# A change to a kernel

A Trainium2 kernel in Tile for eight cores. Each change is traced through the code before it is run; then its result is given, and at the end why.

## The inputs

From the reference program:

~~~python
kernel_name = 'mk_adaln_d1_jaxref_r8_7c14a1'
~~~

The reference program's inputs, by name, type and shape, before any split over the cores:

~~~text
L0_attn_x: bfloat16 [8, 512, 128]
L0_attn_A: bfloat16 [64, 64]
L0_attn_Bw: bfloat16 [64, 128]
L0_attn_Bb: bfloat16 [64]
L0_attn_Cw: bfloat16 [128, 64]
L0_attn_Cb: bfloat16 [128]
L0_attn_Dw: bfloat16 [128, 128]
L0_attn_Db: bfloat16 [128]
L0_attn_W_ih: bfloat16 [384, 128]
L0_attn_b_ih: bfloat16 [384]
L0_attn_W_hh: bfloat16 [384, 128]
L0_attn_b_hh: bfloat16 [384]
L0_attn_proj_w: bfloat16 [128, 128]
L0_attn_proj_b: bfloat16 [128]
L0_attn_gate_w: bfloat16 [2, 128]
L0_attn_gate_b: bfloat16 [2]
L0_ffn_gate_w: bfloat16 [8, 128]
L0_ffn_w1: bfloat16 [8, 128, 512]
L0_ffn_b1: bfloat16 [8, 512]
L0_ffn_w2: bfloat16 [8, 512, 128]
L0_ffn_b2: bfloat16 [8, 128]
L0_c: bfloat16 [8, 128]
L0_wmod: bfloat16 [128, 768]
~~~

## The kernel

This version passes the check below.

~~~python
from contextlib import ExitStack
from concourse import mybir
import concourse.bass as bass
from concourse.masks import make_identity
F32 = mybir.dt.float32
BF = mybir.dt.bfloat16
F16 = mybir.dt.float16
I32 = mybir.dt.int32
AF = mybir.ActivationFunctionType
ALU = mybir.AluOpType
AX = mybir.AxisListType
ET = mybir.EngineType
CORES = ("core_a", "core_b", "hbm")
T = 512
D = 128
NG = 12
WU = 56
C = 8
NJ = 32
TOL_G = 2.0 ** -3.5
TOL_S = 2.0 ** -4
def input_shard_spec():
    return {"L0_attn_x": (CORES, None, None), "L0_c": (CORES, None)}
def kernel(tc, ins, outs):
    nc = tc.nc
    out = outs[0]
    g = lambda n: ins["L0_attn_" + n]
    te, ve, se, gp, sy = nc.tensor, nc.vector, nc.scalar, nc.gpsimd, nc.sync
    with ExitStack() as ctx:
        cp = ctx.enter_context(tc.tile_pool(name="const", bufs=1))
        wk = ctx.enter_context(tc.tile_pool(name="work", bufs=2))
        pp = ctx.enter_context(tc.tile_pool(name="psum", bufs=1, space=bass.MemoryType.PSUM))
        def bank(tag, shape, dt=F32):
            return pp.tile(shape, dt, name=tag, tag=tag)
        def toks(i, off=0):
            lo = off + 256 * (i // 2) + i % 2
            return slice(lo, lo + 255, 2)
        def load(eng, name, shape, src):
            t = cp.tile(shape, BF, name=name)
            dst = t[:].rearrange("p (a b) d -> p a (b d)", b=2) if name == "x" else t[:]
            eng.dma_start(out=dst, in_=src)
            return t
        order = tc.manual_schedule(engines={ET.PE, ET.Activation, ET.DVE, ET.Pool})
        order.__enter__()
        zer = cp.tile([128, 4, 128], F16, name="zer")
        ve.memset(zer[:], 0.0)
        eps = cp.tile([128, 1], F32, name="eps")
        ve.memset(eps[:], 1e-5)
        x = load(sy, "x", [128, 4, D], ins["L0_attn_x"][0].rearrange("(a p b) d -> p a b d", p=128, b=2).rearrange("p a b d -> p a (b d)"))
        wmod = load(gp, "wmod", [128, 768], ins["L0_wmod"][:, :])
        wih = load(se, "wih", [128, 3, D], g("W_ih")[:, :].rearrange("(c p) d -> p c d", p=128))
        ccol = load(sy, "ccol", [128, 1], ins["L0_c"][0].unsqueeze(1))
        se.preload_act_table_set("natural_log_exp_and_others")
        whh = load(se, "whh", [128, 3, D], g("W_hh")[:, :].rearrange("(c p) d -> p c d", p=128))
        bih = load(sy, "bih", [1, 384], g("b_ih")[:].unsqueeze(0))
        bhh = load(sy, "bhh", [1, 384], g("b_hh")[:].unsqueeze(0))
        sBw = load(sy, "sBw", [64, D], g("Bw")[:, :])
        sA = load(sy, "sA", [64, 2, 64], g("A")[:, :].unsqueeze(1).to_broadcast([64, 2, 64]))
        bbr = load(sy, "bbr", [1, 2, 64], g("Bb")[:].unsqueeze(0).unsqueeze(0).to_broadcast([1, 2, 64]))
        idb = cp.tile([128, 128], BF, name="idb")
        make_identity(nc, idb[:])
        sDw = load(sy, "sDw", [128, D], g("Dw")[:, :])
        sPw = load(sy, "sPw", [128, D], g("proj_w")[:, :])
        sCw = load(sy, "sCw", [128, 2, 64], g("Cw")[:, :].unsqueeze(1).to_broadcast([128, 2, 64]))
        sgw = load(sy, "sgw", [2, D], g("gate_w")[:, :])
        cbr = load(sy, "cbr", [1, D], g("Cb")[:].unsqueeze(0))
        dbr = load(sy, "dbr", [1, D], g("Db")[:].unsqueeze(0))
        pbr = load(sy, "pbr", [1, D], g("proj_b")[:].unsqueeze(0))
        gbr = load(sy, "gbr", [1, 2], g("gate_b")[:].unsqueeze(0))
        fgw = load(sy, "fgw", [8, D], ins["L0_ffn_gate_w"][:, :])
        b1r = load(sy, "b1r", [32, D], ins["L0_ffn_b1"][:, :].rearrange("e (c p) -> (e c) p", p=128))
        b2r = load(sy, "b2r", [8, D], ins["L0_ffn_b2"][:, :])
        w2 = load(sy, "w2", [128, 32, D], ins["L0_ffn_w2"][:, :, :].rearrange("e (c p) h -> p (e c) h", p=128))
        w1 = load(sy, "w1", [128, 8, 512], ins["L0_ffn_w1"][:, :, :].rearrange("e h f -> h e f"))
        ones = cp.tile([1, D], BF, name="ones")
        gp.memset(ones[:], 1.0)
        half = cp.tile([1, 1], BF, name="half")
        gp.memset(half[:], 0.5)
        idh = cp.tile([128, 128], F16, name="idh")
        gp.tensor_copy(idh[:], idb[:])
        atb = cp.tile([128, 128], BF, name="atb")
        gp.memset(atb[:], 0.0)
        bxp = cp.tile([128, WU + 256], F16, name="bxp")
        G = [cp.tile([128, T + 2], F16, name=f"G{i}") for i in range(2)]
        for t_ in G:
            gp.memset(t_[:, 0:2], 0.0)
        GL = G[(NG - 1) % 2]
        INJ = cp.tile([128, 4, 4, 128], F16, name="INJ")
        nw = cp.tile([128, 192], F16, name="nw")
        idf = cp.tile([128, 128], F32, name="idf")
        w8 = cp.tile([128, 8], F32, name="w8")
        oneb = cp.tile([128, 1], BF, name="oneb")
        nid = nw[:, 64:192]
        gp.memset(nw[:], 0.0)
        gp.tensor_scalar(nid, idh[:], -1.0, None, ALU.mult)
        gp.tensor_copy(idf[:], idb[:])
        gp.memset(oneb[:], 1.0)
        zt = [[cp.tile([128, 130], F16, name=f"z{j}_{q}") for q in range(2)] for j in range(4)]
        hT = cp.tile([128, T], F16, name="hT")
        wihT = cp.tile([128, 3, D], BF, name="wihT")
        whhT = cp.tile([128, 3, D], BF, name="whhT")
        bwT = cp.tile([128, 64], BF, name="bwT")
        oW = cp.tile([128, 3, D], F16, name="oW")
        cwT, dwT, pwT = oW[:, 0, :], oW[:, 1, :], oW[:, 2, :]
        gwT = cp.tile([128, 2], BF, name="gwT")
        fb_ = cp.tile([128, 40], F32, name="fb_")
        fgT, b1T = fb_[:, 0:8], fb_[:, 8:40]
        modc = cp.tile([128, 4], F32, name="modc")
        bcol = cp.tile([128, 7], F32, name="bcol")
        gab = cp.tile([128, 2, D], F32, name="gab")
        gaB, gbB = gab[:, 0, :], gab[:, 1, :]
        gx = cp.tile([128, 4, 2], F32, name="gx")
        ybr = cp.tile([1, 2, D], F16, name="ybr")
        w2g = cp.tile([128, 32, D], BF, name="w2g")
        b2g = cp.tile([8, D], F16, name="b2g")
        S = cp.tile([128, 256], F16, name="S")
        Sw = cp.tile([128, NJ], F16, name="Sw")
        Shi = cp.tile([128, 256], BF, name="Shi")
        Slo = cp.tile([128, 256], BF, name="Slo")
        st = cp.tile([128, 4, 6], F32, name="st")
        mv = cp.tile([128, 4, 2], F32, name="mv")
        sd = cp.tile([128, 4], F32, name="sd")
        rs = cp.tile([128, 4], F32, name="rs")
        xn = cp.tile([128, 4, D], F16, name="xn")
        csb = cp.tile([128, 128], F16, name="csb")
        cc_ = cp.tile([128, 3], F32, name="cc_")
        def keep_clock(n, tag="X3"):
            warm = bank(tag, [128, 512])
            for _ in range(n):
                te.matmul(warm[:], zer[:, 0, :], zer[:].rearrange("p a b -> p (a b)"), start=True, stop=True)
        keep_clock(6)
        wtp = bank("ZA", [128, 3, D], BF)
        for k in range(3):
            te.transpose(wtp[:, k, :], wih[:, k, :], idb[:])
        keep_clock(1)
        wtq = bank("s0", [128, 3, D], BF)
        for k in range(3):
            te.transpose(wtq[:, k, :], whh[:, k, :], idb[:])
        keep_clock(1)
        for i in range(4):
            ve.bn_stats(st[:, i, :], x[:, i, :])
        ve.tensor_scalar(cc_[:, 0:1], ccol[:], -80.0, None, ALU.max)
        for i in range(4):
            ve.bn_aggr(mv[:, i, :], st[:, i, :])
        se.activation(cc_[:, 1:2], cc_[:, 0:1], AF.Exp, scale=-1.0)
        se.activation(sd[:], mv[:, :, 1], AF.Ln, bias=eps[:])
        ve.tensor_copy(wihT[:, 0:2, :], wtp[:, 0:2, :])
        ve.tensor_scalar(cc_[:, 1:2], cc_[:, 1:2], 1.0, None, ALU.add)
        ve.tensor_copy(wihT[:, 2, :], wtp[:, 2, :])
        ve.reciprocal(cc_[:, 2:3], cc_[:, 1:2])
        ve.tensor_scalar(csb[:], ccol[:].to_broadcast([128, 128]), cc_[:, 2:3], None, ALU.mult)
        se.activation(rs[:], sd[:], AF.Exp, scale=-0.5)
        se.preload_act_table_set("silu_and_others")
        mcp = bank("X0", [128, 16])
        for k, j in enumerate((1, 0, 4, 3)):
            te.matmul(mcp[:, k:k + 1], wmod[:, j * D:(j + 1) * D], csb[:, 0:1], start=True, stop=True)
        mbp = bank("X2", [128, 256])
        te.matmul(mbp[:, 0:128], csb[:], wmod[:, 256:384], start=True, stop=True)
        te.matmul(mbp[:, 128:256], csb[:], wmod[:, 640:768], start=True, stop=True)
        xtp = [bank(z_, [128, 256], F16) for z_ in ("ZB", "ZA")]
        for i in (3, 0, 1, 2):
            (gp if i == 3 else ve).tensor_scalar(xn[:, i, :], x[:, i, :], mv[:, i, 0:1], rs[:, i:i + 1], ALU.subtract, ALU.mult)
        for i in (0, 1, 2, 3):
            te.transpose(xtp[i // 2][:, i % 2 * D:(i % 2 + 1) * D], xn[:, i, :], idh[:])
        ve.tensor_scalar(modc[:, 0:4:2], mcp[:, 0:4:2], 1.0, None, ALU.add)
        ve.tensor_copy(modc[:, 1:4:2], mcp[:, 1:4:2])
        for j in range(4):
            for q in range(2):
                gp.memset(zt[j][q][:, 0:2], 0.0)
        for e in range(8):
            gp.memset(w8[:, e:e + 1], float(8 - e))
        mcq = bank("X1", [128, 16])
        one_, hf_ = ones[:, 0:1], half[:, 0:1]
        col = lambda row, q: row[:, q * D:(q + 1) * D]
        for k, (rows, wt) in enumerate((
                ((col(bih, 0), col(bhh, 0)), one_), ((col(bih, 1), col(bhh, 1)), one_), ((col(bih, 2),), one_),
                ((col(bhh, 2),), hf_), ((bbr[:].rearrange("o a b -> o (a b)"),), one_),
                ((col(bih, 0), col(bhh, 0)), hf_), ((col(bih, 1), col(bhh, 1)), hf_))):
            for m, row in enumerate(rows):
                te.matmul(mcq[:, k:k + 1], row, wt, start=m == 0, stop=m == len(rows) - 1)
        stp = bank("s1", [128, 128], BF)
        te.transpose(stp[:, 64:128], sBw[:], idb[0:64, 0:64])
        te.transpose(stp[:, 0:64], sA[:].rearrange("m a k -> m (a k)"), idb[0:64, 0:64])
        keep_clock(1)
        ile = lambda ap: ap.rearrange("d (q p) -> d p q", q=2)
        two = lambda ap: ap.rearrange("d (p q) -> d p q", q=2)
        ve.tensor_scalar(two(hT[:, 0:256]), ile(xtp[0][:]), modc[:, 0:1], modc[:, 1:2], ALU.mult, ALU.add)
        se.activation(two(hT[:, 256:512]), ile(xtp[1][:]), AF.Identity, bias=modc[:, 1:2], scale=modc[:, 0:1])
        se.copy(whhT[:, 0:2, :], wtq[:, 0:2, :])
        se.copy(bcol[:], mcq[:, 0:7])
        ve.tensor_copy(bwT[:], stp[:, 64:128])
        ve.tensor_copy(atb[0:64, 0:64], stp[0:64, 0:64])
        ve.tensor_copy(atb[64:128, 64:128], stp[64:128, 0:64])
        ve.tensor_scalar(whhT[:, 2, :], wtq[:, 2, :], 0.5, None, ALU.mult)
        for j in range(3):
            gp.tensor_copy(INJ[:, j, 0, :], bcol[:, 3:4].to_broadcast([128, 128]))
        sg = cp.tile([128, 256], F32, name="sg")
        ab = cp.tile([128, 256], F32, name="ab")
        mbs = cp.tile([128, 256], F32, name="mbs")
        state = [None]
        step_no = [-WU]
        live = {}
        last = []
        def ssm_pe():
            s = step_no[0]
            if s >= C:
                return
            if "ssm" not in live:
                live["ssm"] = bank("s1", [128, 2, NJ])
            p = live["ssm"][:, s % 2, :]
            i0 = WU + s
            te.matmul(p, idh[:], bxp[:, i0:i0 + 8 * (NJ - 1) + 1:8], start=True, stop=state[0] is None)
            if state[0] is not None:
                te.matmul(p, atb[:], state[0], start=False, stop=True)
            live["p"] = p
        def ssm_act():
            s = step_no[0]
            if s >= C:
                return
            step_no[0] += 1
            if s >= 0:
                o = S[:, s:s + 8 * (NJ - 1) + 1:8]
            elif s == -1:
                o = Sw[:]
            else:
                o = wk.tile([128, NJ], F16, name="ss")[:]
            last.append(se.activation(o, live["p"], AF.Silu))
            state[0] = o
        first = cp.tile([128, 2, 4, 128], F16, name="first")
        X = {}
        Z = [bank(z_, [128, 4, 128]) for z_ in ("ZA", "ZB")]
        U = {}
        NU = 4 * NG
        def unit(u):
            if u not in U:
                j = u % 4
                U[u] = {q: wk.tile([128, 128], F16, name=f"{q}{j}")[:] for q in ("tr", "tz", "zc", "pm", "nn")}
                U[u]["z"] = zt[j][(u // 4) % 2]
                if u < 4:
                    U[u]["tr"], U[u]["tz"] = first[:, 0, u, :], first[:, 1, u, :]
            return U[u]
        def zr(u, q):
            return Z[(u + 1 + q) % 2][:, 2 * ((u % 4) // 2) + q, :]
        def pe_inj(u):
            if 4 <= u < NU:
                if u % 4 not in X:
                    X[u % 4] = bank(f"X{u % 4}", [128, 2, 128])
                te.matmul(X[u % 4][:], idh[:], INJ[:, u % 4, 0:2, :], start=True, stop=False, skip_group_check=True)
        def keep_warm(u, n):
            for _ in range(n):
                te.matmul(X[u % 4][:], zer[:, 0, :], zer[:, 0:2, :], start=False, stop=False, skip_group_check=True)
        def pe_w(u):
            if 4 <= u < NU:
                k, j = u // 4, u % 4
                hp = G[(k - 1) % 2][:, 128 * j + 1:128 * j + 129]
                te.matmul(X[j][:, 1, :], whhT[:, 0, :], hp, start=False, stop=False, skip_group_check=True)
                te.matmul(X[j][:, 0, :], whhT[:, 2, :], hp, start=False, stop=True, skip_group_check=True)
        def pe_wz(u):
            if 4 <= u < NU:
                k, j = u // 4, u % 4
                hp = G[(k - 1) % 2][:, 128 * j + 1:128 * j + 129]
                te.matmul(zr(u, 0), idh[:], INJ[:, j, 2, :], start=True, stop=False, skip_group_check=True)
                te.matmul(zr(u, 0), whhT[:, 1, :], hp, start=False, stop=True, skip_group_check=True)
        def act_r(u):
            if 4 <= u < NU:
                j, t_ = u % 4, unit(u)
                se.activation(t_["tr"], X[j][:, 1, :], AF.Tanh, scale=0.5)
        def act_z(u):
            if 4 <= u < NU:
                j, t_ = u % 4, unit(u)
                se.activation(t_["tz"], zr(u, 0), AF.Tanh, scale=0.5)
        def pool_zc(u):
            if 0 <= u < NU:
                gp.tensor_scalar(unit(u)["zc"], unit(u)["tz"], -0.5, 0.5, ALU.mult, ALU.add)
        def pool_zz(u):
            if 0 <= u < NU:
                gp.tensor_scalar(unit(u)["z"][:, 2:130], unit(u)["tz"], 0.5, 0.5, ALU.mult, ALU.add)
        def dve_pm(u):
            if 4 <= u < NU:
                j, t_ = u % 4, unit(u)
                ve.scalar_tensor_tensor(t_["pm"], t_["tr"], 1.0, X[j][:, 0, :], ALU.add, ALU.mult)
            elif u < 4:
                ve.tensor_scalar(unit(u)["pm"], unit(u)["tr"], 1.0, bcol[:, 3:4], ALU.add, ALU.mult)
        def pe_injn(u):
            if 0 <= u < NU:
                te.matmul(zr(u, 1), idh[:], INJ[:, u % 4, 3, :], start=True, stop=False, skip_group_check=True)
        def pe_pm(u):
            if 0 <= u < NU:
                te.matmul(zr(u, 1), idh[:], unit(u)["pm"], start=False, stop=True, skip_group_check=True)
        def act_n(u):
            if 0 <= u < NU:
                last.append(se.activation(unit(u)["nn"], zr(u, 1), AF.Tanh))
        def dve_b(u):
            if 0 <= u:
                t_, lo = unit(u), 128 * (u % 4)
                ve.tensor_tensor(G[(u // 4) % 2][:, lo + 2:lo + 130], t_["zc"], t_["nn"], ALU.mult)
        def dve_scan(u):
            if 0 <= u:
                g_ = G[(u // 4) % 2][:, 128 * (u % 4) + 1:128 * (u % 4) + 130]
                ve.tensor_tensor_scan(g_, unit(u)["z"][:, 1:130], g_, 0.0, ALU.mult, ALU.add)
        flag = cp.tile([1, 1], I32, name="flag")
        def okays():
            ve.tensor_scalar(okb[:], okt[:], 1.0, None, ALU.is_le)
        def decide():
            tot = bank("X1", [1, 1])
            for q in range(3):
                live["tot"] = te.matmul(tot[:], okb[:, q:q + 1], oneb[:], start=q == 0, stop=q == 2)
            last.append(se.copy(flag[:], tot[:]))
        extra = {}
        def later(n, f):
            extra.setdefault(n, []).append(f)
        gt = cp.tile([128, 4, 2], F32, name="gt")
        cpb = cp.tile([1, 2, D], F32, name="cpb")
        def prep(n):
            if n == 2:
                tw = live["tw"] = bank("s0", [128, 512], BF)
                te.transpose(tw[:, 384:386], sgw[:], idb[0:2, 0:2])
                te.transpose(tw[:, 0:128], sCw[:].rearrange("f a s -> f (a s)"), idb[:])
                gp.tensor_scalar(sg[:], mbs[:], 0.0, 2.0, ALU.is_ge, ALU.mult)
            elif n == 3:
                te.transpose(live["tw"][:, 128:256], sDw[:], idb[:])
                te.transpose(live["tw"][:, 256:384], sPw[:], idb[:])
                te.transpose(live["tw"][:, 386:394], fgw[:], idb[0:8, 0:8])
                te.transpose(live["tw"][:, 394:426], b1r[:], idb[0:32, 0:32])
            elif n == 4:
                ve.tensor_copy(gwT[:], live["tw"][:, 384:386])
                gp.tensor_scalar(sg[:], sg[:], -1.0, None, ALU.add)
            elif n == 7:
                gp.tensor_tensor(ab[:], mbs[:], sg[:], ALU.mult)
            elif n == 6:
                ve.tensor_copy(fb_[:], live["tw"][:, 386:426])
            elif n == 9:
                gp.tensor_scalar(ab[:], ab[:], 0.25, None, ALU.max)
            elif n == 12:
                gp.tensor_tensor(gab[:].rearrange("p a d -> p (a d)"), ab[:], sg[:], ALU.mult)
            elif 14 <= n < 17:
                q = n - 14
                ve.tensor_tensor(oW[:, q, :], live["tw"][:, q * D:(q + 1) * D], gaB, ALU.mult)
                if n == 16:
                    gp.tensor_tensor(cpb[:, 0, :], cbr[:], dbr[:], ALU.add)
            elif n == 18:
                p = live["gp"] = bank("s0", [128, 4, 2])
                te.matmul(p[:], ones[:], gbr[:].unsqueeze(1).to_broadcast([1, 4, 2]), start=True, stop=False, skip_group_check=True)
                for i in range(4):
                    te.matmul(p[:, i, :], hT[:, toks(i)], gwT[:], start=False, stop=True, skip_group_check=True)
                gp.tensor_copy(cpb[:, 1, :], pbr[:])
            elif n == 19:
                se.activation(gt[:], live["gp"][:], AF.Tanh, scale=0.5)
            elif n == 20:
                ve.tensor_scalar(gx[:], gt[:], 0.5, 0.5, ALU.mult, ALU.add)
                gp.tensor_tensor(ybr[:, 0, :], cpb[:, 0, :], gab[0:1, 0, :], ALU.mult)
            elif n == 22:
                gp.tensor_tensor(ybr[:, 1, :], cpb[:, 1, :], gab[0:1, 0, :], ALU.mult)
            elif n == 24:
                gp.tensor_tensor(b2g[:], b2r[:], gab[0:8, 1, :], ALU.mult)
            elif n in (26, 28, 30):
                y0_part((n - 26) // 2)
        def after(later_, earlier):
            for e_ in earlier:
                tc.add_manual_dep(later_.ins, e_.ins.name, mybir.DependencyInfo(
                    mybir.DependencyClass.NoSync, mybir.DependencyReason.DATA), reason="table order")
        okt = cp.tile([128, 3], F32, name="okt")
        okb = cp.tile([128, 3], BF, name="okb")
        junk = cp.tile([128, 256], F16, name="junk")
        def seams():
            dsp = bank("s1", [128, NJ])
            te.matmul(dsp[:], idh[:], Sw[:], start=True, stop=False, skip_group_check=True)
            te.matmul(dsp[:, 1:NJ], nid, S[:, 7:8 * (NJ - 1):8], start=False, stop=False, skip_group_check=True)
            te.matmul(dsp[:, 0:1], nw[:, 0:128], S[:, 255:256], start=False, stop=True, skip_group_check=True)
            se.activation(junk[:, 0:NJ], dsp[:], AF.Square, scale=1.0 / TOL_S, accum_out=okt[:, 2:3])
        def change(h):
            a_, b_ = G[(NG - 2) % 2], G[(NG - 1) % 2]
            p = live.setdefault("chg", None) or bank("X0", [128, T])
            live["chg"] = p
            sl = slice(2 + 256 * h, 258 + 256 * h)
            te.matmul(p[:, 256 * h:256 * h + 256], idh[:], a_[:, sl], start=True, stop=False, skip_group_check=True)
            te.matmul(p[:, 256 * h:256 * h + 256], nid, b_[:, sl], start=False, stop=True, skip_group_check=True)
        def measure(h):
            se.activation(junk[:], live["chg"][:, 256 * h:256 * h + 256], AF.Square, scale=1.0 / TOL_G, accum_out=okt[:, h:h + 1])
        x1 = cp.tile([128, 4, D], F32, name="x1")
        t1s = cp.tile([128, 4, D], F32, name="t1s")
        def y0_bias(hf):
            return te.matmul(live["y"][hf][:], ones[:], ybr[:, 0:1, :].to_broadcast([1, 2, D]), start=True, stop=False, skip_group_check=True)
        def y0_tok(i):
            te.matmul(live["y"][i // 2][:, i % 2, :], hT[:, toks(i)], dwT, start=False, stop=False, skip_group_check=True)
        def y0_part(k):
            if k == 0:
                live["y"] = [bank("s0", [128, 2, D])]
                y0_bias(0)
            else:
                y0_tok(k - 1)
        def y1_half(hf, parts):
            if hf == 1:
                live["y"].append(bank("s1", [128, 2, D]))
                y0_bias(1)
                y0_tok(2)
                y0_tok(3)
            rows = slice(64 * hf, 64 * hf + 64)
            for q in range(2):
                for p_ in parts:
                    te.matmul(live["y"][hf][:, q, :], p_[rows, q:256:2], oW[rows, 0, :], start=False, stop=p_ is parts[-1], skip_group_check=True)
        def y1_scale(i):
            ys = wk.tile([128, D], F32, name="ys")
            se.mul(ys[:], live["y"][i // 2][:, i % 2, :], gx[:, i, 0:1])
            live["t1s"] = gp.tensor_tensor(t1s[:, i, :], ys[:], x[:, i, :], ALU.add)
        def idle(n):
            if "idle" not in live:
                live["idle"] = bank("X2", [128, T])
            for _ in range(n):
                te.matmul(live["idle"][:, 0:256], zer[:, 0, :], zer[:, 0:2, :], start=True, stop=True)
        def y2_bias():
            y2 = bank("X3", [128, 4, D])
            b = te.matmul(y2[:], ones[:], ybr[:, 1:2, :].to_broadcast([1, 4, D]), start=True, stop=False, skip_group_check=True)
            after(b, [live["tot"]])
            live["y2b"] = b
            return y2
        def sp():
            if "sp" not in live and step_no[0] < C:
                live["sp"] = True
                ssm_pe()
        def sa():
            if live.pop("sp", None):
                ssm_act()
        gin = {k: bank(b_, [128, 2, 256]) for k, b_ in enumerate(("X1", "X3", "X0"))}
        def gate_in(k, h):
            te.matmul(gin[k][:, h, :], wihT[:, k, :], hT[:, 256 * h:256 * h + 256], start=True, stop=True)
        def first_gate(q, h):
            se.activation(first[:, q, 2 * h:2 * h + 2, :], gin[q][:, h, :].rearrange("p (s t) -> p s t", s=2),
                          AF.Tanh, scale=0.5, bias=bcol[:, 5 + q:6 + q])
        def inj_n(h):
            ve.tensor_scalar(INJ[:, 2 * h:2 * h + 2, 3, :], gin[2][:, h, :].rearrange("p (s t) -> p s t", s=2),
                             bcol[:, 2:3], None, ALU.add)
        def inj_rz(q):
            se.activation(INJ[:, :, 1 + q, :], gin[q][:].rearrange("p h (s t) -> p (h s) t", s=2),
                          AF.Identity, bias=bcol[:, q:q + 1])
        bp = bank("s0", [128, WU + 256])
        gate_in(0, 0)
        gate_in(2, 0)
        gate_in(1, 0)
        first_gate(0, 0)
        inj_n(0)
        first_gate(1, 0)
        keep_clock(1, "s1")
        gate_in(0, 1)
        gate_in(2, 1)
        pe_injn(0)
        pe_injn(1)
        dve_pm(0)
        dve_pm(1)
        pe_pm(0)
        pe_pm(1)
        gate_in(1, 1)
        ve.tensor_scalar(unit(0)["zc"], unit(0)["tz"], -0.5, 0.5, ALU.mult, ALU.add)
        inj_n(1)
        pool_zz(0)
        pool_zc(1)
        pool_zz(1)
        gp.tensor_copy(INJ[:, 3, 0, :], bcol[:, 3:4].to_broadcast([128, 128]))
        te.matmul(bp[:], bbr[:].rearrange("o a b -> o (a b)"), one_.to_broadcast([1, WU + 256]), start=True, stop=False, skip_group_check=True)
        te.matmul(bp[0:64, WU:], bwT[:], hT[:, 0:256], start=False, stop=True, skip_group_check=True)
        te.matmul(bp[64:128, :], bwT[:], hT[:, 256 - WU:512], start=False, stop=True, skip_group_check=True)
        te.matmul(bp[0:64, 0:WU], zer[:, 0, 0:64], zer[:, 0, 0:WU], start=True, stop=True, skip_group_check=True)
        keep_clock(1, "s1")
        first_gate(0, 1)
        act_n(0)
        act_n(1)
        first_gate(1, 1)
        inj_rz(0)
        for n in range(NU):
            if n == NU - 2:
                okays()
            odd = n % 2 == 1
            if not odd and n > 0:
                sp()
                sa()
            act_r(n + 3)
            pe_wz(n + 3)
            if n > 0:
                pe_injn(n + 2)
            if odd:
                sp()
            dve_b(n)
            if n == 0:
                pe_injn(2)
            dve_pm(n + 2)
            if odd:
                sa()
            pe_pm(n + 2)
            if n >= 2:
                pe_inj(n + 4)
            prep(n)
            dve_scan(n)
            pool_zc(n + 2)
            act_z(n + 3)
            pool_zz(n + 2)
            if not odd and n > 0:
                sp()
                sa()
            act_n(n + 2)
            if n == 0:
                inj_rz(1)
                se.copy(bxp[:], bp[:])
            if n == 1:
                se.copy(mbs[:], mbp[:])
            if n < 2:
                pe_inj(n + 4)
            if n < 4:
                keep_warm(n + 4, 2)
            pe_w(n + 4)
            if n == NU - 2:
                decide()
            for f in extra.get(n, []):
                f()
            if step_no[0] == C and "sp" not in live:
                step_no[0] += 1
                seams()
                y1_half(0, [S])
                live["end"] = [lambda: y1_half(1, [S])] + [lambda i=i: y1_scale(i) for i in range(4)]
            elif live.get("end"):
                live["end"].pop(0)()
            if n >= NU - 4:
                idle(2)
            if n == 4 * (NG - 1) - 2:
                change(0)
                measure(0)
            if n == 4 * (NG - 1) - 1:
                change(1)
                measure(1)
        assert step_no[0] > C
        for f in live["end"]:
            f()
        y2 = y2_bias()
        idle(2)
        order.__exit__(None, None, None)
        xn2 = cp.tile([128, 4, D], F32, name="xn2")
        h2f = cp.tile([128, T], F32, name="h2f")
        h2b = cp.tile([128, T], BF, name="h2b")
        selw = cp.tile([128, 4, 8], F32, name="selw")
        sel16 = cp.tile([128, 4, 8], F16, name="sel16")
        acc = cp.tile([128, 4, D], F32, name="acc")
        mine = cp.tile([128, 4, D], BF, name="mine")
        every = [cp.tile([128, 8, 256], BF, name=f"every{q}") for q in range(2)]
        s2 = cp.tile([128, 4, 6], F32, name="s2")
        m2 = cp.tile([128, 4, 2], F32, name="m2")
        d2 = cp.tile([128, 4], F32, name="d2")
        r2 = cp.tile([128, 4], F32, name="r2")
        rot = [0]
        def ubank(shape, dt=F32):
            rot[0] += 1
            return bank(("X0", "X1", "X2", "s0", "s1", "X3")[rot[0] % 6], shape, dt)
        def fuse():
            mark = se.copy(junk[0:1, 0:1], GL[0:1, T + 1:T + 2])
            table = se.preload_act_table_set("natural_log_exp_and_others")
            after(table, [mark])
            for i in range(4):
                te.matmul(y2[:, i, :], GL[:, toks(i, 2)], pwT, start=False, stop=True, skip_group_check=True)
            warm = bank("s1", [128, T])
            for _ in range(6):
                te.matmul(warm[:], zer[:, 0, :], zer[:].rearrange("p a b -> p (a b)"), start=True, stop=True)
            h2p = [bank(z_, [128, 256]) for z_ in ("ZA", "ZB")]
            for hf in range(2):
                hh = slice(2 * hf, 2 * hf + 2)
                for i in (2 * hf, 2 * hf + 1):
                    ve.scalar_tensor_tensor(x1[:, i, :], y2[:, i, :], gx[:, i, 1:2], t1s[:, i, :], ALU.mult, ALU.add)
                for i in (2 * hf, 2 * hf + 1):
                    ve.bn_stats(s2[:, i, :], x1[:, i, :])
                for i in (2 * hf, 2 * hf + 1):
                    ve.bn_aggr(m2[:, i, :], s2[:, i, :])
                ln = se.activation(d2[:, hh], m2[:, hh, 1], AF.Ln, bias=eps[:])
                after(ln, [table])
                se.activation(r2[:, hh], d2[:, hh], AF.Exp, scale=-0.5)
            for hf in range(2):
                for q in range(2):
                    i = 2 * hf + q
                    ve.tensor_scalar(xn2[:, i, :], x1[:, i, :], m2[:, i, 0:1], r2[:, i:i + 1], ALU.subtract, ALU.mult)
                    te.transpose(h2p[hf][:, q * D:(q + 1) * D], xn2[:, i, :], idf[:])
                sl = slice(hf * 256, hf * 256 + 256)
                se.activation(h2b[:, sl], h2p[hf][:], AF.Identity, bias=modc[:, 3:4], scale=modc[:, 2:3])
                se.activation(h2f[:, sl], h2p[hf][:], AF.Identity, bias=modc[:, 3:4], scale=modc[:, 2:3])
        def gating():
            t8 = lambda nm: cp.tile([128, 4, 8], F32, name=nm)
            t1_ = lambda nm: cp.tile([128, 4], F32, name=nm)
            bc = lambda v: v[:].unsqueeze(2).to_broadcast([128, 4, 8])
            lp = ubank([128, 4, 8])
            for i in range(4):
                te.matmul(lp[:, i, :], h2f[:, i * D:(i + 1) * D], fgT, start=True, stop=True)
            mx, sm, ew, em = (t1_(q) for q in ("mx", "sm", "ew", "em"))
            dl, ex, eq, oh = (t8(q) for q in ("dl", "ex", "eq", "oh"))
            ve.tensor_reduce(mx[:], lp[:], AX.X, ALU.max)
            ve.tensor_tensor(dl[:], lp[:], bc(mx), ALU.subtract)
            se.activation(ex[:], dl[:], AF.Exp)
            ve.scalar_tensor_tensor(eq[:], dl[:], 0.0, w8[:].unsqueeze(1).to_broadcast([128, 4, 8]), ALU.is_ge, ALU.mult)
            ve.tensor_reduce(em[:], eq[:], AX.X, ALU.max)
            ve.tensor_tensor(oh[:], eq[:], bc(em), ALU.is_equal)
            ve.tensor_reduce(sm[:], ex[:], AX.X, ALU.add)
            ve.reciprocal(ew[:], sm[:])
            ve.tensor_tensor(selw[:], oh[:], bc(ew), ALU.mult)
            ve.tensor_copy(sel16[:], selw[:])
        swT = cp.tile([8, T], F16, name="swT")
        def bias_2():
            swp = ubank([8, T], F16)
            for i in range(4):
                te.transpose(swp[:, i * D:(i + 1) * D], sel16[:, i, :], idh[:])
            se.copy(swT[:], swp[:])
        def bias_2b():
            b2p = ubank([128, 4, D])
            for i in range(4):
                te.matmul(b2p[:, i, :], swT[:, i * D:(i + 1) * D], b2g[:], start=True, stop=True)
            ve.tensor_tensor(acc[:], b2p[:], acc[:], ALU.add)
        def up(e, i0, ni, on_dve):
            hid = wk.tile([128, 4, D * ni], BF, name=f"hid{ni}", bufs=2)
            for c in range(4):
                u = ubank([128, D * ni])
                te.matmul(u[:], w1[:, e, c * D:(c + 1) * D], h2b[:, i0 * D:(i0 + ni) * D], start=True, stop=True)
                col = b1T[:, 4 * e + c:4 * e + c + 1]
                if c in on_dve:
                    ve.tensor_scalar(hid[:, c, :], u[:], col, 0.0, ALU.add, ALU.max)
                else:
                    se.activation(hid[:, c, :], u[:], AF.Relu, bias=col)
            return e, i0, ni, hid
        flip = [0]
        def down(e, i0, ni, hid):
            flip[0] ^= 1
            o = bank(("ZA", "ZB")[flip[0]], [128, ni, D])
            for q in range(ni):
                for c in range(4):
                    te.matmul(o[:, q, :], hid[:, c, q * D:(q + 1) * D], w2g[:, 4 * e + c, :], start=c == 0, stop=c == 3)
            return e, i0, ni, o
        def add(e, i0, ni, o):
            dst = mine if e == 7 else acc
            src = x1 if e == 0 else acc
            for q in range(ni):
                i = i0 + q
                ve.scalar_tensor_tensor(dst[:, i, :], o[:, q, :], selw[:, i, e:e + 1], src[:, i, :], ALU.mult, ALU.add)
        def send(hf):
            with tc.collective(replica_groups=[list(range(8))], shared_outs=[every[hf][:]], sems=1) as cc:
                (recv,) = cc.sems
                cc.remote_dma_broadcast_einops(every[hf][:], mine[:, 2 * hf:2 * hf + 2, :].rearrange("p n d -> p (n d)"),
                                               remote_sem=recv, repeat="R p f -> S p R f")
                cc.wait_inc(recv, 16, acquire=[every[hf][:]])
            sy.dma_start(out=out[:, hf * 256:hf * 256 + 256, :].rearrange("r (p n) d -> p r (n d)", p=128),
                         in_=every[hf][:])
        fr = nc.values_load(flag[0:1, 0:1], min_val=0, max_val=384)
        with tc.If(fr < 384):
            fb = cp
            bxf = fb.tile([64, T], F32, name="bxf")
            pb = bank("s0", [64, T])
            te.matmul(pb[:], bwT[:], hT[:], start=True, stop=True)
            ve.tensor_scalar(bxf[:], pb[:], bcol[0:64, 4:5], None, ALU.add)
            atf = fb.tile([64, 64], F32, name="atf")
            ve.tensor_copy(atf[:], atb[0:64, 0:64])
            wf = fb.tile([128, 3, D], F32, name="wf")
            ve.tensor_copy(wf[:], whhT[:])
            IC = fb.tile([128, 4, T], F16, name="IC")
            for q in range(4):
                ve.tensor_copy(IC[:, q, :].rearrange("p (s t) -> p s t", s=4), INJ[:, :, q, :])
            hs = fb.tile([64, 1], F32, name="hs")
            ve.memset(hs[:], 0.0)
            hr = fb.tile([128, 1], F32, name="hr")
            ve.memset(hr[:], 0.0)
            Sf = fb.tile([64, T], F32, name="Sf")
            with tc.For_i(0, T) as t:
                at = bass.ds(t, 1)
                cin = fb.tile([128, 4], F32, name="cin")
                ve.tensor_copy(cin[:], IC[:, :, at].rearrange("p a o -> p (a o)"))
                bx1 = fb.tile([64, 1], F32, name="bx1")
                ve.tensor_copy(bx1[:], bxf[:, at])
                pu = bank("s1", [64, 1])
                te.matmul(pu[:], atf[:], hs[:], start=True, stop=True)
                pg = bank("ZA", [128, 4])
                for k in range(3):
                    te.matmul(pg[:, k:k + 1], wf[:, k, :], hr[:], start=True, stop=True)
                se.activation(hs[:], pu[:], AF.Silu, bias=bx1[:])
                ve.tensor_copy(Sf[:, at], hs[:])
                pre = fb.tile([128, 3], F32, name="pre")
                ve.tensor_tensor(pre[:, 0:1], pg[:, 0:1], cin[:, 1:2], ALU.add)
                ve.tensor_tensor(pre[:, 1:2], pg[:, 1:2], cin[:, 2:3], ALU.add)
                ve.tensor_tensor(pre[:, 2:3], pg[:, 2:3], cin[:, 0:1], ALU.add)
                tg = fb.tile([128, 2], F32, name="tg")
                se.activation(tg[:], pre[:, 0:2], AF.Tanh, scale=0.5)
                nv = fb.tile([128, 1], F32, name="nv")
                ve.scalar_tensor_tensor(nv[:], tg[:, 0:1], 1.0, pre[:, 2:3], ALU.add, ALU.mult)
                nt = fb.tile([128, 1], F32, name="nt")
                se.activation(nt[:], nv[:], AF.Tanh, bias=cin[:, 3:4])
                zz = fb.tile([128, 1], F32, name="zz")
                ve.tensor_scalar(zz[:], tg[:, 1:2], 0.5, 0.5, ALU.mult, ALU.add)
                df = fb.tile([128, 1], F32, name="df")
                ve.tensor_tensor(df[:], hr[:], nt[:], ALU.subtract)
                ve.scalar_tensor_tensor(hr[:], df[:], zz[:], nt[:], ALU.mult, ALU.add)
                ve.tensor_copy(GL[:, bass.ds(t + 2, 1)], hr[:])
            fhi = fb.tile([64, T], BF, name="fhi")
            ve.tensor_copy(fhi[:], Sf[:])
            flo = fb.tile([64, T], BF, name="flo")
            ve.tensor_tensor(flo[:], Sf[:], fhi[:], ALU.subtract)
            for o, i_ in ((Shi, fhi), (Slo, flo)):
                ve.tensor_copy(o[0:64, :], i_[:, 0:256])
                sy.dma_start(out=o[64:128, :], in_=i_[:, 256:512])
            live["y"] = [bank("s0", [128, 2, D])]
            y0_bias(0)
            y0_tok(0)
            y0_tok(1)
            for hf in range(2):
                y1_half(hf, [Shi, Slo])
            for i in range(4):
                y1_scale(i)
        order = tc.manual_schedule(engines={ET.PE, ET.Activation, ET.DVE, ET.Pool})
        order.__enter__()
        fuse()
        for e in range(8):
            after(gp.tensor_tensor(w2g[:, 4 * e:4 * e + 4, :], w2[:, 4 * e:4 * e + 4, :],
                                   gbB.unsqueeze(1).to_broadcast([128, 4, D]), ALU.mult), [live["t1s"]])
        steps = [(0, 0, 2, (0, 1)), (0, 2, 2, (1,))] + [(e, 0, 4, (2,)) for e in range(1, 6)] + [
            (6, 0, 2, (2,)), (7, 0, 2, (1, 3)), (6, 2, 2, (2,)), (7, 2, 2, (1, 3))]
        hids, outs_ = [], []
        for k, st_ in enumerate(steps):
            hids.append(up(*st_))
            if k == 0:
                gating()
            if k >= 1:
                outs_.append(down(*hids[k - 1]))
                if k == 2:
                    bias_2()
                if k == 3:
                    bias_2b()
                add(*outs_[k - 1])
                if steps[k - 1][:2] == (7, 0):
                    order.__exit__(None, None, None)
                    send(0)
                    order = tc.manual_schedule(engines={ET.PE, ET.Activation, ET.DVE, ET.Pool})
                    order.__enter__()
        add(*down(*hids[-1]))
        order.__exit__(None, None, None)
        send(1)
~~~

## The check

Each version is built for the chip and then run in the instruction-level simulator with its race detector on. The run must end, and the outputs must be finite and agree with the reference within bounds. A version can fail by a data race, a semaphore race, a deadlock, NaN or inf, wrong values, a read of memory that it has not written, or a refusal by the build. The simulator fills memory that was never written with NaN and refuses most reads of bytes that still belong to an earlier tile. Tile gives a tile its slot at its first write; tiles of one tag take their slots in the order in which the code first writes them, while other ready work may be reordered; a deadlock over slots is found when the kernel is built. The race detector takes semaphore waits and drains, with what follows from them, as order. Queue order serves between TensorE's matmuls and transposes, except in the row-tile case below; on another engine it does not order a compute instruction's write after an earlier compute instruction's read, whatever the distance. It also counts as data races, when nothing orders them, two engines on one PSUM bank and 32-partition quadrant, reads included; two matmuls from different row tiles of one tiling mode into one bank and quadrant; and two Pool instructions in which different Q7 cores both read or both write the same 16 partitions, the cores being counted from each operand's start partition. A wait on an engine's compute instruction covers its earlier compute instructions. Most reads of SBUF or PSUM bytes last written under another tensor's name are refused, padding included.

## Change 1, to the kernel above

~~~diff
--- before.py
+++ after.py
@@ -14,7 +14,7 @@
 T = 512
 D = 128
 NG = 12
-WU = 56
+WU = 52
 C = 8
 NJ = 32
 TOL_G = 2.0 ** -3.5
@@ -188,6 +188,8 @@
         se.activation(two(hT[:, 256:512]), ile(xtp[1][:]), AF.Identity, bias=modc[:, 1:2], scale=modc[:, 0:1])
         se.copy(whhT[:, 0:2, :], wtq[:, 0:2, :])
         se.copy(bcol[:], mcq[:, 0:7])
+        mbs = cp.tile([128, 256], F32, name="mbs")
+        ve.tensor_copy(mbs[:], mbp[:])
         ve.tensor_copy(bwT[:], stp[:, 64:128])
         ve.tensor_copy(atb[0:64, 0:64], stp[0:64, 0:64])
         ve.tensor_copy(atb[64:128, 64:128], stp[64:128, 0:64])
@@ -196,7 +198,6 @@
             gp.tensor_copy(INJ[:, j, 0, :], bcol[:, 3:4].to_broadcast([128, 128]))
         sg = cp.tile([128, 256], F32, name="sg")
         ab = cp.tile([128, 256], F32, name="ab")
-        mbs = cp.tile([128, 256], F32, name="mbs")
         state = [None]
         step_no = [-WU]
         live = {}
@@ -312,11 +313,12 @@
         gt = cp.tile([128, 4, 2], F32, name="gt")
         cpb = cp.tile([1, 2, D], F32, name="cpb")
         def prep(n):
+            if n == 4:
+                gp.tensor_scalar(sg[:], mbs[:], 0.0, 2.0, ALU.is_ge, ALU.mult)
             if n == 2:
                 tw = live["tw"] = bank("s0", [128, 512], BF)
                 te.transpose(tw[:, 384:386], sgw[:], idb[0:2, 0:2])
                 te.transpose(tw[:, 0:128], sCw[:].rearrange("f a s -> f (a s)"), idb[:])
-                gp.tensor_scalar(sg[:], mbs[:], 0.0, 2.0, ALU.is_ge, ALU.mult)
             elif n == 3:
                 te.transpose(live["tw"][:, 128:256], sDw[:], idb[:])
                 te.transpose(live["tw"][:, 256:384], sPw[:], idb[:])
@@ -324,37 +326,38 @@
                 te.transpose(live["tw"][:, 394:426], b1r[:], idb[0:32, 0:32])
             elif n == 4:
                 ve.tensor_copy(gwT[:], live["tw"][:, 384:386])
+            elif n == 7:
                 gp.tensor_scalar(sg[:], sg[:], -1.0, None, ALU.add)
-            elif n == 7:
+            elif n == 10:
                 gp.tensor_tensor(ab[:], mbs[:], sg[:], ALU.mult)
             elif n == 6:
                 ve.tensor_copy(fb_[:], live["tw"][:, 386:426])
-            elif n == 9:
+            elif n == 12:
                 gp.tensor_scalar(ab[:], ab[:], 0.25, None, ALU.max)
-            elif n == 12:
+            elif n == 15:
                 gp.tensor_tensor(gab[:].rearrange("p a d -> p (a d)"), ab[:], sg[:], ALU.mult)
-            elif 14 <= n < 17:
-                q = n - 14
+            elif n in (17, 19, 21):
+                q = (n - 17) // 2
                 ve.tensor_tensor(oW[:, q, :], live["tw"][:, q * D:(q + 1) * D], gaB, ALU.mult)
-                if n == 16:
+                if n == 17:
                     gp.tensor_tensor(cpb[:, 0, :], cbr[:], dbr[:], ALU.add)
-            elif n == 18:
+            elif n == 22:
                 p = live["gp"] = bank("s0", [128, 4, 2])
                 te.matmul(p[:], ones[:], gbr[:].unsqueeze(1).to_broadcast([1, 4, 2]), start=True, stop=False, skip_group_check=True)
                 for i in range(4):
                     te.matmul(p[:, i, :], hT[:, toks(i)], gwT[:], start=False, stop=True, skip_group_check=True)
                 gp.tensor_copy(cpb[:, 1, :], pbr[:])
-            elif n == 19:
+            elif n == 23:
                 se.activation(gt[:], live["gp"][:], AF.Tanh, scale=0.5)
-            elif n == 20:
+            elif n == 24:
                 ve.tensor_scalar(gx[:], gt[:], 0.5, 0.5, ALU.mult, ALU.add)
                 gp.tensor_tensor(ybr[:, 0, :], cpb[:, 0, :], gab[0:1, 0, :], ALU.mult)
-            elif n == 22:
+            elif n == 26:
                 gp.tensor_tensor(ybr[:, 1, :], cpb[:, 1, :], gab[0:1, 0, :], ALU.mult)
-            elif n == 24:
+            elif n == 28:
                 gp.tensor_tensor(b2g[:], b2r[:], gab[0:8, 1, :], ALU.mult)
-            elif n in (26, 28, 30):
-                y0_part((n - 26) // 2)
+            elif n in (30, 31, 32):
+                y0_part(n - 30)
         def after(later_, earlier):
             for e_ in earlier:
                 tc.add_manual_dep(later_.ins, e_.ins.name, mybir.DependencyInfo(
@@ -430,8 +433,8 @@
         def inj_n(h):
             ve.tensor_scalar(INJ[:, 2 * h:2 * h + 2, 3, :], gin[2][:, h, :].rearrange("p (s t) -> p s t", s=2),
                              bcol[:, 2:3], None, ALU.add)
-        def inj_rz(q):
-            se.activation(INJ[:, :, 1 + q, :], gin[q][:].rearrange("p h (s t) -> p (h s) t", s=2),
+        def inj_rz(q, h):
+            se.activation(INJ[:, 2 * h:2 * h + 2, 1 + q, :], gin[q][:, h, :].rearrange("p (s t) -> p s t", s=2),
                           AF.Identity, bias=bcol[:, q:q + 1])
         bp = bank("s0", [128, WU + 256])
         gate_in(0, 0)
@@ -465,27 +468,32 @@
         act_n(0)
         act_n(1)
         first_gate(1, 1)
-        inj_rz(0)
+        inj_rz(0, 0)
         for n in range(NU):
-            if n == NU - 2:
+            if n == NU - 3:
                 okays()
             odd = n % 2 == 1
-            if not odd and n > 0:
+            if not odd and n > 1:
                 sp()
                 sa()
-            act_r(n + 3)
-            pe_wz(n + 3)
-            if n > 0:
+            if n != 1:
+                act_r(n + 3)
+                pe_wz(n + 3)
+            if n > 1:
                 pe_injn(n + 2)
-            if odd:
+            if odd and n > 1:
                 sp()
             dve_b(n)
-            if n == 0:
-                pe_injn(2)
+            if n <= 1:
+                pe_injn(n + 2)
             dve_pm(n + 2)
             if odd:
                 sa()
             pe_pm(n + 2)
+            if n == 1:
+                pe_wz(4)
+                act_n(3)
+                act_r(4)
             if n >= 2:
                 pe_inj(n + 4)
             prep(n)
@@ -493,21 +501,23 @@
             pool_zc(n + 2)
             act_z(n + 3)
             pool_zz(n + 2)
-            if not odd and n > 0:
+            if not odd and n > 1:
                 sp()
                 sa()
-            act_n(n + 2)
+            if n != 1:
+                act_n(n + 2)
             if n == 0:
-                inj_rz(1)
+                inj_rz(1, 0)
+            if n == 1:
+                inj_rz(0, 1)
                 se.copy(bxp[:], bp[:])
-            if n == 1:
-                se.copy(mbs[:], mbp[:])
+                inj_rz(1, 1)
             if n < 2:
                 pe_inj(n + 4)
             if n < 4:
                 keep_warm(n + 4, 2)
             pe_w(n + 4)
-            if n == NU - 2:
+            if n == NU - 3:
                 decide()
             for f in extra.get(n, []):
                 f()
@@ -519,7 +529,7 @@
             elif live.get("end"):
                 live["end"].pop(0)()
             if n >= NU - 4:
-                idle(2)
+                idle(2 if n < NU - 1 else 1)
             if n == 4 * (NG - 1) - 2:
                 change(0)
                 measure(0)
@@ -530,7 +540,6 @@
         for f in live["end"]:
             f()
         y2 = y2_bias()
-        idle(2)
         order.__exit__(None, None, None)
         xn2 = cp.tile([128, 4, D], F32, name="xn2")
         h2f = cp.tile([128, T], F32, name="h2f")
@@ -557,26 +566,28 @@
             warm = bank("s1", [128, T])
             for _ in range(6):
                 te.matmul(warm[:], zer[:, 0, :], zer[:].rearrange("p a b -> p (a b)"), start=True, stop=True)
-            h2p = [bank(z_, [128, 256]) for z_ in ("ZA", "ZB")]
-            for hf in range(2):
-                hh = slice(2 * hf, 2 * hf + 2)
-                for i in (2 * hf, 2 * hf + 1):
-                    ve.scalar_tensor_tensor(x1[:, i, :], y2[:, i, :], gx[:, i, 1:2], t1s[:, i, :], ALU.mult, ALU.add)
-                for i in (2 * hf, 2 * hf + 1):
-                    ve.bn_stats(s2[:, i, :], x1[:, i, :])
-                for i in (2 * hf, 2 * hf + 1):
-                    ve.bn_aggr(m2[:, i, :], s2[:, i, :])
-                ln = se.activation(d2[:, hh], m2[:, hh, 1], AF.Ln, bias=eps[:])
-                after(ln, [table])
-                se.activation(r2[:, hh], d2[:, hh], AF.Exp, scale=-0.5)
-            for hf in range(2):
-                for q in range(2):
-                    i = 2 * hf + q
-                    ve.tensor_scalar(xn2[:, i, :], x1[:, i, :], m2[:, i, 0:1], r2[:, i:i + 1], ALU.subtract, ALU.mult)
-                    te.transpose(h2p[hf][:, q * D:(q + 1) * D], xn2[:, i, :], idf[:])
-                sl = slice(hf * 256, hf * 256 + 256)
-                se.activation(h2b[:, sl], h2p[hf][:], AF.Identity, bias=modc[:, 3:4], scale=modc[:, 2:3])
-                se.activation(h2f[:, sl], h2p[hf][:], AF.Identity, bias=modc[:, 3:4], scale=modc[:, 2:3])
+            return table
+        h2p = []
+        def skip(i):
+            ve.scalar_tensor_tensor(x1[:, i, :], y2[:, i, :], gx[:, i, 1:2], t1s[:, i, :], ALU.mult, ALU.add)
+        def stats(hf, table):
+            hh = slice(2 * hf, 2 * hf + 2)
+            for i in (2 * hf, 2 * hf + 1):
+                ve.bn_stats(s2[:, i, :], x1[:, i, :])
+            for i in (2 * hf, 2 * hf + 1):
+                ve.bn_aggr(m2[:, i, :], s2[:, i, :])
+            ln = se.activation(d2[:, hh], m2[:, hh, 1], AF.Ln, bias=eps[:])
+            after(ln, [table])
+            se.activation(r2[:, hh], d2[:, hh], AF.Exp, scale=-0.5)
+        def normed(hf):
+            h2p.append(bank(("ZA", "ZB")[hf], [128, 256]))
+            for q in range(2):
+                i = 2 * hf + q
+                ve.tensor_scalar(xn2[:, i, :], x1[:, i, :], m2[:, i, 0:1], r2[:, i:i + 1], ALU.subtract, ALU.mult)
+                te.transpose(h2p[hf][:, q * D:(q + 1) * D], xn2[:, i, :], idf[:])
+            modulate(hf, h2b)
+        def modulate(hf, dst):
+            se.activation(dst[:, hf * 256:hf * 256 + 256], h2p[hf][:], AF.Identity, bias=modc[:, 3:4], scale=modc[:, 2:3])
         def gating():
             t8 = lambda nm: cp.tile([128, 4, 8], F32, name=nm)
             t1_ = lambda nm: cp.tile([128, 4], F32, name=nm)
@@ -705,16 +716,26 @@
                 y1_scale(i)
         order = tc.manual_schedule(engines={ET.PE, ET.Activation, ET.DVE, ET.Pool})
         order.__enter__()
-        fuse()
+        table = fuse()
+        skip(0)
+        skip(1)
+        stats(0, table)
+        skip(2)
+        skip(3)
+        normed(0)
+        stats(1, table)
         for e in range(8):
             after(gp.tensor_tensor(w2g[:, 4 * e:4 * e + 4, :], w2[:, 4 * e:4 * e + 4, :],
                                    gbB.unsqueeze(1).to_broadcast([128, 4, D]), ALU.mult), [live["t1s"]])
-        steps = [(0, 0, 2, (0, 1)), (0, 2, 2, (1,))] + [(e, 0, 4, (2,)) for e in range(1, 6)] + [
+        steps = [(0, 0, 2, (1,)), (0, 2, 2, (1,))] + [(e, 0, 4, (2,)) for e in range(1, 6)] + [
             (6, 0, 2, (2,)), (7, 0, 2, (1, 3)), (6, 2, 2, (2,)), (7, 2, 2, (1, 3))]
         hids, outs_ = [], []
         for k, st_ in enumerate(steps):
             hids.append(up(*st_))
             if k == 0:
+                normed(1)
+                for hf in range(2):
+                    modulate(hf, h2f)
                 gating()
             if k >= 1:
                 outs_.append(down(*hids[k - 1]))
~~~

### Trace

1. Hunks in order:
 - `WU` goes 56→52, which resizes `bp` and `bxp` to 308 columns and sets `step_no` to -52.
 - `mbs` is copied early by DVE from `mbp` (bank X2) instead of by Activation at n=1.
 - The `prep` trips are renumbered (`sg`, `ab`, `gab`, `oW`, `gx`, `ybr`, `b2g`, `y0_part`; bank s0).
 - `inj_rz` is split by half (banks X1, X3; `INJ`).
 - The loop's first trips are reordered (ZA, ZB, X0, X1).
 - `okays` and `decide` move to n=45, and `idle` calls are trimmed (X2).
 - `fuse` is split into `skip`, `stats`, `normed` and `modulate` (ZA, ZB, X3), with new placement around `up`.
 - The first `steps` entry puts chunk 0 on Activation.

2. Sizes with `WU` = 52. `hT[:, 256 - WU:512]` is columns 204..511, which is 308 and matches `bp[64:128, :]`. `bp[0:64, WU:]` is 256 columns. A row of `bp` is 1232 bytes, inside one 2 KiB bank. The zeroing matmul on `bp[0:64, 0:WU]` has `start=True`, but it comes after both accumulations. The Trainium skill's PSUM page says that such a matmul clears bits, not data, so the finished sums stay. At s=-52, `i0`=0; at s=7, `i0`=59 and the last index is 59+248=307, the last column of `bxp`. A `WU` that is not a multiple of 8 is harmless, because column 8j+`i0` is simply token 8j+s.

3. Step count. Are 60 steps (-52..7) completed, and when? At n=1 neither `sp` runs (`odd and n > 1`), and `sa` finds no "sp" key, so it does nothing. From n=2 an even trip takes two steps and an odd trip one. Twenty pairs, n=2..41, give exactly 60. The final `sa` is at n=41, where `step_no[0] == C` holds; `seams` and `y1_half(0, [S])` run there. The list "end" has five entries, popped at n=42..46. At loop end it is empty and the assert sees 9 > 8.

4. Does `y1_half(0)` find its tile? `y0_part(n - 30)` at n=30, 31, 32 gives k=0, 1, 2: bias, token 0, token 1. It needs `ybr[:, 0]` (n=24) and `dwT` (n=19). `y1_half(1)` opens a new s1 tile at n=42, after the Square of `dsp` at n=41. That trip's matmuls use complete `S` values. All producers precede.

5. The `prep` chain. `sg` at n=4 reads `mbs`; the separate leading `if` lets the `elif n == 4` copy of `gwT` run too. Then `sg` at 7, `ab` at 10 and 12, `gab` at 15, `oW` at 17, 19, 21 with q=0, 1, 2. `cpb` slot 0 is at 17 and slot 1 at 22; `ybr` at 24 and 26; `b2g` at 28. Bank s0: `tw` is last read at n=21, and "gp" is first written at n=22 and read at n=23. `gx` at 24 follows `gt` at 23. The "y" tile takes s0 at n=30. No trip number occurs twice in the chain, so no branch is shadowed.

6. Early `mbs`. Both halves of `mbp` are written by the two `te.matmul(mbp...` lines far above. The DVE read is fp32 from PSUM with one input, which is legal. The next X2 tile is `X[2]` at `pe_inj(6)`, n=2, later than this read. The old definition line is removed, so only one tile bears the name and `prep` sees the written one.

7. Split `inj_rz`: each reader against its writer.
 - `pe_inj(4)`, n=0, reads `INJ[:, 0, 0:2]`; slot 1 comes from `inj_rz(0, 0)` before the loop.
 - `pe_wz(4)`, n=1, reads `INJ[:, 0, 2]` from `inj_rz(1, 0)` at n=0.
 - `pe_inj(5)`, n=1, reads strip 1, also half 0.
 - `pe_wz(5)`, n=2, reads strip 1, half 0.
 - `pe_inj(6)`, n=2, and `pe_wz(6)`, n=3, read strip 2, written by `inj_rz(0, 1)` and `inj_rz(1, 1)` at n=1.
 Shapes are [128, 2, 128] on both sides.

8. Bank reuse there. X1 passes from `gin[0]` to `X[1]` at `pe_inj(5)`; the last reader, `inj_rz(0, 1)`, is written earlier in that trip. X3 passes from `gin[1]` to `X[3]` at `pe_inj(7)`, n=3, after `inj_rz(1, 1)`. X0 passes at n=0, after both `inj_n`. `bp` is copied at n=1, while its first reader through `bxp` and the next s0 tile (`tw`) are at n=2.

9. Trip n=1 in full. PE: `pe_injn(3)`, `pe_pm(3)`, `pe_wz(4)`, `pe_inj(5)`, `keep_warm(5)`, `pe_w(5)`. Activation: `act_n(3)`, `act_r(4)`, `act_z(4)`, `inj_rz(0, 1)`, `bxp` copy, `inj_rz(1, 1)`. Is a partial sum lost? `zr(3, 1)` is Z[1] slot 3 and `zr(4, 0)` is Z[1] slot 0, the same bank. `pe_injn(3)` starts and `pe_pm(3)` closes before `pe_wz(4)` issues `start=True`, so only bits of a finished group are cleared. `act_n(3)` is emitted after `pe_wz(4)`, and Tile serializes same-bank pairs of two engines in one tensor, so it waits for both.

10. Cycle check at n=1. `act_r(4)` needs `pe_w(4)`, emitted at n=0, which needs `dve_scan(0)`. `pe_pm(3)` needs `dve_pm(3)`, whose `tr` comes from `first_gate(0, 1)` before the loop. `pe_inj(5)` needs `inj_rz(0, 1)`, which is behind only `act_z(4)`, fed by `pe_wz(4)`, which is earlier on PE. Every edge points backwards. Coverage: `act_r`, `pe_wz` and `act_n` each occur once per unit, with n=1 taking 4, 4 and 3. At n=2, `pe_wz(5)` completes in Z[0] before `pe_injn(4)` starts there, and `act_n(2)` has read Z[0] earlier.

11. Tail. `okt` columns are written at n=41 (seams), 42 and 43 (`measure`); `okays` at n=45 reads all three. `decide` takes X1, whose unit 45 is last read by `dve_pm(45)` at n=43. `idle` takes X2 at n=44 after `dve_pm(46)` in the same trip. `y2_bias` takes X3, last read by `dve_pm(47)` at n=45. The removed `idle(2)` carried no result.

12. Second half. `skip` fills `x1` 0..1, then `stats(0)`, then `x1` 2..3, `normed(0)`, `stats(1)`. `up` at k=0 reads `h2b[:, 0:256]`, written by `normed(0)`'s `modulate`. `normed(1)` follows before `up` at k=1 reads columns 256..511. `gating` reads `h2f` after both `modulate` calls. `normed` calls `modulate`, which is defined by then.

13. Queue cycle? Activation: Ln0, Exp0, modulate0, Ln1, Exp1, Relu, modulate1. DVE: `normed(0)` scaling, bn of half 1, `up` chunk 1, `normed(1)` scaling. PE: transposes 0, four `up` matmuls, transposes 1. Chunk 1 on DVE needs modulate0 only, and Ln1 needs bn of half 1, ahead of it. No loop forms.

14. Banks there. `ubank` gives X1, X2, s0, s1 to `up` k=0, then X3 to `lp`, after all four `skip` reads of `y2`. The first `down` uses ZB at k=1, after both `modulate` reads of `h2p[1]`; the second uses ZA at k=2, after `h2p[0]`'s late read into `h2f`. `acc` is still filled for all strips before `bias_2b` at k=3.

15. Values. The shorter warm-up changes seam error slightly; `seams` measures it against `TOL_S`, and `tc.If(fr < 384)` recomputes the recurrences otherwise. The bounds themselves are not printed.

16. Weighing: no fault is found. The riskiest new access is `pe_inj(5)` taking bank X1 and `INJ` strip 1 at n=1; it is closed by `inj_rz(0, 1)` standing before it in that trip and `inj_rz(0, 0)` before the loop. The residual doubt is numerical, from the shorter warm-up. The forecast is a pass.

Verdict before the run: it passes the check (chance of passing: 90 in 100).

### Result

The version passed the check.

## Why change 1 passed

A near version deadlocked:

~~~text
concourse.bass_interp.DeadlockException: Deadlock detected!
Tile X2_446 (needed by I-447, InstMatmult from kernel.py::248) is waiting for a slot of tag 'X2' (without tag= or offset=, a tile's tag is its name) of pool 'psum' (bufs=1); all of that tag's slots are held by X2_258.
If the tiles on a line above must be live at the same time, raise bufs= for their tag or give some of them another tag.
Core 0, ins I-449, InstMatmult from kernel.py::319 deadlocked waiting for instruction I-447, InstMatmult from kernel.py::248 to start in instruction I-449
[cut]
~~~

From that version to this one:

~~~diff
--- before.py
+++ after.py
@@ -189,4 +189,6 @@
         se.copy(whhT[:, 0:2, :], wtq[:, 0:2, :])
         se.copy(bcol[:], mcq[:, 0:7])
+        mbs = cp.tile([128, 256], F32, name="mbs")
+        ve.tensor_copy(mbs[:], mbp[:])
         ve.tensor_copy(bwT[:], stp[:, 64:128])
         ve.tensor_copy(atb[0:64, 0:64], stp[0:64, 0:64])
@@ -197,5 +199,4 @@
         sg = cp.tile([128, 256], F32, name="sg")
         ab = cp.tile([128, 256], F32, name="ab")
-        mbs = cp.tile([128, 256], F32, name="mbs")
         state = [None]
         step_no = [-WU]
@@ -512,6 +513,4 @@
                 se.copy(bxp[:], bp[:])
                 inj_rz(1, 1)
-            if n == 3:
-                se.copy(mbs[:], mbp[:])
             if n < 2:
                 pe_inj(n + 4)
~~~

The change could most easily have broken at the handover of bank X2. It holds `mbp`, and psum has one slot per tag, so `X[2]`, first written by `pe_inj(6)` at n=2, cannot take the slot until `mbp`'s last reader is done. In this version that reader is `ve.tensor_copy(mbs[:], mbp[:])`, standing before the loop and reading only the results of the two earlier `mbp` matmuls.

In the near version the reader was `se.copy(mbs[:], mbp[:])` under `if n == 3:`, one trip after `pe_inj(6)`. Under the manual schedule it stood on Activation behind `act_r(6)`, which reads `X[2]`. So `pe_inj(6)` waited for the copy, the copy for `act_r(6)`, and `act_r(6)` for `pe_inj(6)`.

The printed message shows the first of these waits: `X2_446`, needed by I-447, waits for the only slot, held by `X2_258`. `X2_258` is `mbp`, the only earlier tile of that tag, and I-447, from line 248, the matmul of `pe_inj`, is `pe_inj(6)`. I-449, stopped behind I-447, is from line 319, the first `tw` transpose of `prep(2)`. The other two waits follow from the code.

The passing kernel before the change was protected by its copy at n=1. The deciding rule, one slot held until its last reader ends, comes from the message (`bufs=1`) and the code.

On a chip. No chip run of this version is shown, and a pass in the simulator leaves that open.

The trace in hindsight. Step 6 decided it: it puts the next X2 tile at `pe_inj(6)`, n=2, after the moved read. It checks this order without spelling out the cycle that a later read would make.

Step 10 has one false phrase: `inj_rz(0, 1)` "is behind only `act_z(4)`". In trip n=1 Activation also has `act_n(3)` and `act_r(4)` ahead of it, as step 9 lists. Those need `pe_pm(3)`, `pe_wz(4)` and `pe_w(4)`, all earlier on PE than `pe_inj(5)`, so the conclusion stands.

Step 16 names `pe_inj(5)` on X1 as the riskiest access; the near version failed on X2.

Step 15 rested on bounds that are not printed; the pass settles that doubt for the tested inputs.

To carry over. When the last read of a PSUM tile is moved in a manually scheduled loop, check that it comes before the next tile of that single-slot tag is first written, and that its engine's queue does not place it behind a reader of that next tile.
